# A change to a kernel

A Trainium2 kernel in raw Bass. Each change is traced through the code before it is run; then its result is given, and at the end why.

## The inputs

From the reference program:

~~~python
kernel_name = 'mk_conv_seq_d1_conv_nhwc128_r2_d59a15'
~~~

The reference program's inputs, by name, type and shape:

~~~text
x: float32 [32, 32, 32, 64]
L0_conv_ln1_g: float32 [64]
L0_conv_ln1_b: float32 [64]
L0_conv_qkv_w: float32 [64, 192]
L0_conv_qkv_b: float32 [192]
L0_conv_proj_w: float32 [64, 64]
L0_conv_proj_b: float32 [64]
L0_conv_rpb: float32 [225, 4]
L0_conv_ln2_g: float32 [64]
L0_conv_ln2_b: float32 [64]
L0_conv_fc1_w: float32 [64, 256]
L0_conv_fc1_b: float32 [256]
L0_conv_fc2_w: float32 [256, 64]
L0_conv_fc2_b: float32 [64]
~~~

## The kernel

This version passes the check below. Parts that the changes do not touch are left out, as marked.

~~~python
from contextlib import ExitStack
import numpy as np
import concourse.bass as bass
from concourse import mybir
F32, F32R, I32 = mybir.dt.float32, mybir.dt.float32r, mybir.dt.int32
ACT = mybir.ActivationFunctionType
ALU = mybir.AluOpType
AXX = mybir.AxisListType.X
P = 128
BATCH, SIDE, C = 32, 32, 64
WIN, SHIFT, HEADS = 8, 4, 4
HD = C // HEADS
N = WIN * WIN
FF = 4 * C
GI = P // SIDE
GROUPS = BATCH // GI
ROW = SIDE * C
PIECE = WIN * C
PIECES = ROW // PIECE
STEPS = 2 * GI
PAIRS = STEPS * GROUPS
BANK = 512
IMG = 4 * P
S = GROUPS * PIECES
# ... lines 25 to 31 stand in the diff
    at = np.stack(np.meshgrid(np.arange(WIN), np.arange(WIN), indexing="ij")).reshape(2, -1)
    rel = (at[:, :, None] - at[:, None, :]).transpose(1, 2, 0) + (WIN - 1)
    index = rel[..., 0] * (2 * WIN - 1) + rel[..., 1]
    return index[BY_COLUMN][:, BY_COLUMN]
def shift_masks():
    region = np.zeros((SIDE, SIDE), np.int32)
    parts = (slice(0, -WIN), slice(-WIN, -SHIFT), slice(-SHIFT, None))
    for a, hs in enumerate(parts):
        for b, ws in enumerate(parts):
            region[hs, ws] = 3 * a + b
    k = SIDE // WIN
    win = region.reshape(k, WIN, k, WIN).transpose(0, 2, 1, 3).reshape(k, k, N)[:, :, BY_COLUMN]
    out = np.zeros((2, N, 2, 2, N), np.float32)
    for v, wi in enumerate((0, k - 1)):
        for wj in range(k):
# ... lines 47 to 90 stand in the diff
            return ctx.enter_context(nc.sbuf_tensor(name, [P, *shape], dtype))
        def sem(name):
            return ctx.enter_context(nc.semaphore(name))
        def psum(name, banks):
            return ctx.enter_context(nc.psum_tensor(name, [P, banks * BANK], F32))
# ... lines 96 to 102 stand in the diff
        xT = [sb(f"xT{i}", GI * IMG) for i in range(2)]
        qT = [sb(f"qT{i}", IMG) for i in range(2)]
        kT = [sb(f"kT{i}", IMG) for i in range(2)]
        kX = [sb(f"kX{i}", 2, IMG) for i in range(2)]
        vX = [sb(f"vX{i}", 32, VW) for i in range(2)]
        probs = [sb(f"probs{i}", 2 * BANK) for i in range(4)]
# ... lines 109 to 115 stand in the diff
        stat_mean = sb("stat_mean", SIDE)
        stat_sq = sb("stat_sq", SIDE)
        stat_var = sb("stat_var", SIDE)
        stat_rstd = sb("stat_rstd", SIDE)
        minus_half = sb("minus_half", SIDE)
        one_over_c = sb("one_over_c", SIDE)
        eps = sb("eps", SIDE)
        ident = sb("ident", P)
        v_bias = sb("v_bias", P)
        y_bias = sb("y_bias", C)
        y_upper = sb("y_upper", C)
        pick = sb("pick", P)
        pick_r = sb("pick_r", P, dtype=F32R)
        y_rows = sb("y_rows", BANK, dtype=F32R)
        bias = sb("bias", 3, BANK)
        params = sb("params", sum(width for _, width in PARAM_COLUMNS))
        def param(name):
            at = 0
            for other, width in PARAM_COLUMNS:
                if other == name:
                    return params[:, at:at + width]
                at += width
# ... lines 138 to 144 stand in the diff
        w1 = sb("w1", FF)
        bqkv = sb("bqkv", 2)
        bf1 = sb("bf1", 2)
        xT2 = [sb(f"xT2_{i}", BANK) for i in range(2)]
        y2T = [sb(f"y2T{i}", BANK) for i in range(2)]
        hidden = [[probs[2 * i + half] for half in range(2)] for i in range(2)]
        xT2_bank = [scores[:, 0:BANK], scores[:, BANK:2 * BANK]]
        fc1_bank = [trans, outs2]
        fc2_bank, y2_bank = work
        x_loaded, params_in = [sem(f"x_loaded{i}") for i in range(2)], sem("params_in")
        pool_ready, zeroed, vX_zeroed = sem("pool_ready"), sem("zeroed"), sem("vX_zeroed")
        params_ready, bias_made = sem("params_ready"), sem("bias_made")
        y_bias_summed, y_bias_made = sem("y_bias_summed"), sem("y_bias_made")
        upper_made, rows_made = sem("upper_made"), sem("rows_made")
        w1_ready, biases_summed = sem("w1_ready"), sem("biases_summed")
        scores_ready, scores_taken = sem("scores_ready"), sem("scores_taken")
        negmax_ready, shifted, probs_ready = sem("negmax_ready"), sem("shifted"), sem("probs_ready")
# ... lines 162 to 169 stand in the diff
        ln_rstd, xn_ready = sem("ln_rstd"), sem("xn_ready")
        xT2_ready, xT2_copied = sem("xT2_ready"), sem("xT2_copied")
        fc1_ready, gelu_done = sem("fc1_ready"), sem("gelu_done")
        fc2_ready, y2T_copied = sem("fc2_ready"), sem("y2T_copied")
        y2_ready, out_ready, stored = sem("y2_ready"), sem("out_ready"), sem("stored")
        xn_v = xn[:, :].rearrange("q (p c w f) -> q p c w f", p=2, c=WIN, w=2)
        def first_half(G, i):
            before = (i - 1) % PIECES
            return (xn_v[:, before // 2, SHIFT:WIN, before % 2, :],
                    x[:, G * ROW + i * PIECE:][:, 0:SHIFT * C], i * WIN, SHIFT)
# ... lines 180 to 182 left out
        def halves(G, i):
            found = [first_half(G, i)] if i else []
# ... lines 185 to 195 left out
        def rows_of(hbm, g, c0=0, c1=SIDE):
            for a in range(GI):
                for r0, r1, s0 in ((0, SIDE - SHIFT, SHIFT), (SIDE - SHIFT, SIDE, 0)):
                    rows = hbm[g * GI + a:g * GI + a + 1, s0:s0 + r1 - r0, c0:c1]
                    yield (x[SIDE * a + r0:SIDE * a + r1, g * ROW + c0 * C:g * ROW + c1 * C],
                           rows.rearrange("o r c f -> (o r) (c f)"))
        @block.sync
        def _(sp):
            def load(g):
                if g >= 2:
                    sp.wait_ge(x_loaded[g % 2], 16 * COPIES * (g // 2))
                for dst, src in rows_of(x_d, g):
# ... lines 208 to 215 stand in the diff
                                     kT[par][C * (1 - w) + odd:C * (2 - w):2, :])\
                          .then_inc(kX_loaded[par], 16)
            load(0)
            sp.dma_start(params[:, :], params_d).then_inc(params_in, 16)
            load(1)
            sp.wait_ge(zeroed, 2)
# ... lines 222 to 228 stand in the diff
                if n >= 0 and s == 2 and g + 3 < GROUPS:
                    load(g + 3)
            stores = 0
            for g in range(GROUPS):
                last = g == GROUPS - 1
                for i in range(PIECES):
                    if i < PIECES - 1 and not last:
                        continue
                    sp.wait_ge(out_ready, PIECES * g + i + 1)
                    c0, c1 = (WIN * i, WIN * (i + 1)) if last else (0, SIDE)
                    for src, dst in rows_of(out_d, g, c0, c1):
                        sp.dma_start(dst, src).then_inc(stored, 16)
                        stores += 1
            sp.wait_ge(stored, 16 * stores)
        @block.gpsimd
        def _(pool):
# ... lines 245 to 247 left out
            nc.gpsimd.memset(ident[:, :], 0.0).then_inc(pool_ready, 1)
            pool.wait_ge(pool_ready, 1)
            nc.gpsimd.affine_select(out=ident[:, :], in_=ident[:, :], compare_op=ALU.not_equal,
                                    fill=1.0, base=0, pattern=[[-1, P]], channel_multiplier=1)\
# ... lines 252 to 254 left out
            def mean(sums, means, cols):
# ... lines 256 to 259 left out
            def rstd(u, j):
# ... lines 261 to 267 left out
            def centre(dst, src, c0, n):
                m = stat_mean[:, c0:c0 + n].unsqueeze(2).to_broadcast([P, n, C])
                return nc.gpsimd.tensor_tensor(dst, src.rearrange("q (a f) -> q a f", f=C), m, ALU.add)
            def scale(u, j):
# ... lines 272 to 274 left out
                nc.gpsimd.tensor_tensor(chunk, chunk, r, ALU.mult).then_inc(xn_ready, 1)
            def centre2(s):
                r = s % PIECES
                mean(S + s + 1, MEANS + s + 1, slice(r * WIN, (r + 1) * WIN))
                if s >= PIECES:
                    pool.wait_ge(xT2_ready, s - 3)
                centre(xn[:, r * PIECE:(r + 1) * PIECE].rearrange("q (a f) -> q a f", f=C),
                       x[:, s * PIECE:(s + 1) * PIECE], r * WIN, WIN).then_inc(ln_centred, 1)
            mean(PIECES, 1, slice(0, SIDE))
            centre(*first_half(0, 0))
            centre(*second_half(0, 0)).then_inc(ln_centred, 1)
            centre(*first_half(0, 1)).then_inc(ln_centred, 1)
            for j in range(PIECES):
# ... lines 288 to 294 stand in the diff
                for group, i in ln_at("scale", n):
                    scale(PIECES * group + i, i)
                for group, i in ln_at("mean", n):
                    if group < GROUPS:
                        a, b = ((0, 2), None, (2, 3), (3, 4))[i]
                        mean(PIECES * group + b, means_before(group, i), slice(a * WIN, b * WIN))
# ... lines 301 to 314 stand in the diff
                for group, j in ln_at("rstd", n):
                    rstd(PIECES * group + j, j)
            for n in range(PAIRS):
                shift_pair(n)
                norm(n)
            for s in range(S - 2):
                if s + 4 < S:
                    centre2(s + 4)
                if s + 3 >= PIECES and s + 3 < S:
                    rstd(S + s + 3, (s + 3) % PIECES)
        @block.vector
        def _(dve):
# ... lines 327 to 330 left out
            def square_sum(u, r):
                dve.wait_ge(ln_squares, u + 1)
                nc.vector.tensor_reduce(stat_sq[:, r * WIN:(r + 1) * WIN],
                                        squares[r % 2][:, :].rearrange("q (a f) -> q a f", f=C),
                                        AXX, ALU.add).then_inc(ln_sq, 1)
            def scale_rows(u, j):
# ... lines 337 to 339 left out
                nc.vector.tensor_tensor(chunk, chunk, r, ALU.mult).then_inc(xn_ready, 1)
# ... lines 341 to 349 left out
            done = nc.vector.memset(pick[32:33, :], 1.0)
            done.then_inc(zeroed, 1)
# ... lines 352 to 355 left out
            for half, i in ((second_half, 1), (first_half, 2), (second_half, 2), (first_half, 3),
                            (second_half, 3)):
                dst, src, c0, n = half(0, i)
                done = nc.vector.tensor_tensor(
                    dst, src.rearrange("q (a f) -> q a f", f=C),
                    stat_mean[:, c0:c0 + n].unsqueeze(2).to_broadcast([P, n, C]), ALU.add)
                if half == second_half and i > 1:
                    done.then_inc(ln_centred, 1)
# ... lines 364 to 370 left out
            dve.wait_ge(y_bias_summed, 1)
            nc.vector.tensor_tensor(y_bias[:, :], outs[:, 0:C], bproj[:, :], ALU.add)\
              .then_inc(y_bias_made, 1)
            for j in range(PIECES):
# ... lines 375 to 381 left out
                for at in ((0, 1), (2,))[j]:
                    nc.vector.tensor_tensor(
                        bias[:, at, :].rearrange("q (h p m) -> q h p m", h=HEADS, p=2), r, m,
                        ALU.add).then_inc(bias_made, 1)
            def make_rows():
# ... lines 387 to 399 left out
                nc.vector.tensor_scalar(w1[:, :], w1raw[:, :], gain[:, 1:2], None, ALU.mult)\
                  .then_inc(w1_ready, 1)
            dve.wait_ge(bias_made, 3)
            def bias_and_max(n):
                k = n % 2
                e = probs[n % 4]
                dve.wait_ge(scores_ready, n + 1)
                nc.vector.tensor_tensor(
                    e[:, :].rearrange("q (u a m) -> q a u m", u=2, a=2),
                    scores[:, :].rearrange("q (a u m) -> q a u m", a=2, u=2),
# ... lines 410 to 416 stand in the diff
                dve.wait_ge(outs_ready, n + 1)
                nc.vector.reciprocal(inverse[n % 2][:, :], o[:, :, HD]).then_inc(inverse_ready, 1)
                dve.wait_ge(inverse_ready, n + 1)
                nc.vector.tensor_tensor(o_rows[n % 2][:, :].rearrange("q (t d) -> q t d", d=HD),
                                        o[:, :, 0:HD],
                                        inverse[n % 2][:, :].unsqueeze(2).to_broadcast([P, 16, HD]),
                                        ALU.mult).then_inc(outs_taken, 1)
            def norm(n):
                for group, i in ln_at("square_sum", n):
                    square_sum(PIECES * group + i, i)
                for group, i in ln_at("sum", n):
                    if group == GROUPS:
                        sum2(i)
                        continue
                    if i == 0:
                        dve.wait_ge(x_loaded[group % 2], 16 * COPIES * (group // 2 + 1))
                        dve.wait_ge(ln_mean, means_before(group - 1, 3))
                    row_sum(x[:, group * ROW + i * PIECE:][:, 0:PIECE], i)
# ... lines 435 to 468 stand in the diff
                    dst = x[:, (s - 3) * PIECE:(s - 2) * PIECE]
                    nc.vector.tensor_tensor(dst, y2_bank[:, :], dst, ALU.add).then_inc(out_ready, 1)
                if s + 4 < S:
                    sum2(s + 4)
                if PIECES <= s + 2 < S:
                    scale_rows(S + s + 2, (s + 2) % PIECES)
                if PIECES <= s + 3 < S:
                    square_sum(S + s + 3, (s + 3) % PIECES)
        @block.scalar
        def _(act):
            def square(u, j, centred):
                act.wait_ge(ln_centred, centred)
                if u >= 2:
                    act.wait_ge(ln_sq, u - 1)
# ... lines 483 to 510 stand in the diff
            nc.scalar.activation(bqkv[:, 1:2], scores[:, 1:2], ACT.Copy).then_inc(params_ready, 1)
            nc.scalar.activation(v_bias[:, :], scores[:, 2:3].to_broadcast([P, P]), ACT.Copy)\
              .then_inc(params_ready, 1)
            nc.scalar.activation(bqkv[:, 0:1], scores[:, 0:1], ACT.Copy, scale=float(HD) ** -0.5)\
              .then_inc(params_ready, 1)
            nc.scalar.activation(bf1[:, :], scores[:, 3:5], ACT.Copy).then_inc(params_ready, 1)
# ... lines 517 to 523 left out
            def copy_trans(n):
                act.wait_ge(trans_ready, n + 1)
                nc.scalar.activation(probsT[n % 2][:, :], trans[:, :], ACT.Copy)\
                  .then_inc(trans_copied, 1)
            def copy_oT(n):
                act.wait_ge(oT_ready, n + 1)
                g, s = divmod(n, STEPS)
                dst = oT[g % 2][:, :].rearrange("q (a i r) -> q i a r", i=2 * STEPS, r=WIN)
                nc.scalar.activation(
                    dst[:, 2 * s:2 * s + 2],
                    outsT[:, 0:2 * P].rearrange("q (i a r) -> q i a r", i=2, r=WIN), ACT.Copy)\
                  .then_inc(oT_copied, 1)
            for n in range(PAIRS + TAIL):
                if n < PAIRS:
                    exp(n)
                for group, j in ln_at("square", n):
                    u = PIECES * group + j
# ... lines 541 to 553 stand in the diff
                  .then_inc(xT2_copied, 1)
            def gelu(s):
                for half in range(2):
                    act.wait_ge(fc1_ready, 2 * s + half + 1)
                    nc.scalar.activation(hidden[s % 2][half][:, :], fc1_bank[half][:, :],
                                         ACT.Gelu_apprx_tanh, bias=bf1[:, half:half + 1])\
# ... lines 560 to 565 left out
            for s in range(S + 1):
# ... lines 567 to 570 left out
                if PIECES <= s + 3 < S:
                    square(S + s + 3, (s + 3) % PIECES, S + s + 4)
                if s:
                    copy_y2T(s - 1)
        @block.tensor
        def _(pe):
# ... lines 577 to 626 stand in the diff
                mm(scores[:, t:t + 1], wraw[:, t, :], shift[:, 0:1], stop=False)
                mm(scores[:, t:t + 1], ident[:, :], bqkv_raw[:, t:t + 1], start=False)
            for t in range(2):
                mm(scores[:, 3 + t:4 + t], w1raw[0:C, t * P:(t + 1) * P], shift[0:C, 1:2], stop=False)
                done = mm(scores[:, 3 + t:4 + t], ident[:, :], bf1_raw[:, t:t + 1], start=False)
            done.then_inc(biases_summed, 1)
            def warm(n):
# ... lines 634 to 653 stand in the diff
                    for p in range(2):
                        at = (2 * k + u) * P + p * N
                        for w in range(2):
                            for hh in range(2):
                                rows = slice(32 * (2 * w + hh), 32 * (2 * w + hh + 1))
                                out = scores[w * N:(w + 1) * N, hh * BANK + u * 256:][:, 0:256]\
                                    .rearrange("q (h p m) -> q p h m", h=2, p=2)[:, p]
                                done = mm(out, qT[two][rows, at:at + N], kX[two][rows, :, at:at + N])
                done.then_inc(scores_ready, 1)
            def transpose_probs(n):
                pe.wait_ge(probs_ready, n + 1)
                if n:
                    pe.wait_ge(trans_copied, n)
                for t in range(8):
                    done = nc.tensor.transpose(trans[:, t * P:(t + 1) * P],
                                               probs[n % 4][:, t * P:(t + 1) * P], ident[:, :])
                done.then_inc(trans_ready, 1)
            def weigh(n):
                image, k = divmod(n, 2)
                if k == 0:
                    copied("V", image // GI, image % GI)
                pe.wait_ge(trans_copied, n + 1)
                if n:
                    pe.wait_ge(outs_taken, n)
                else:
                    pe.wait_ge(y_bias_made, 1)
                for u in range(2):
# ... lines 681 to 690 stand in the diff
                if n:
                    pe.wait_ge(oT_copied, n)
                for u in range(2):
                    done = nc.tensor.transpose(outsT[:, u * P:(u + 1) * P],
                                               o_rows[n % 2][:, u * P:(u + 1) * P], ident[:, :])
                done.then_inc(oT_ready, 1)
            def transpose_piece(s):
                pe.wait_ge(xn_ready, S + s + 1)
                if s >= 2:
                    pe.wait_ge(xT2_copied, s - 1)
                else:
                    pe.wait_ge(scores_taken, PAIRS)
                for k in range(4):
                    at = s % PIECES * PIECE + k * P
                    done = nc.tensor.transpose(xT2_bank[s % 2][:, k * P:(k + 1) * P],
                                               xn[:, at:at + P], ident[:, :])
                done.then_inc(xT2_ready, 1)
            score(0)
            for n in range(PAIRS + TAIL):
# ... lines 710 to 737 stand in the diff
                    if s:
                        pe.wait_ge(gelu_done, 2 * s - 1 + half)
                    for w in range(2):
                        rows = slice(C * w, C * (w + 1))
                        done = mm(fc1_bank[half][:, w * BANK:(w + 1) * BANK],
                                  w1[rows, half * P:(half + 1) * P], xT2[s % 2][rows, :])
                    done.then_inc(fc1_ready, 1)
            def fc2(s):
                if s:
                    pe.wait_ge(y2T_copied, s)
                for half in range(2):
                    pe.wait_ge(gelu_done, 2 * s + half + 1)
                    for w in range(2):
                        done = mm(fc2_bank[C * w:C * (w + 1), :], w2[:, half, :],
                                  hidden[s % 2][half][:, w * BANK:(w + 1) * BANK], start=half == 0,
                                  stop=half == 1)
                done.then_inc(fc2_ready, 1)
            def transpose_y2(s):
# ... lines 756 to 758 left out
                for k in range(4):
                    done = nc.tensor.transpose(y2_bank[:, k * P:(k + 1) * P],
                                               y2T[s % 2][:, k * P:(k + 1) * P], ident[:, :])
                done.then_inc(y2_ready, 1)
# ... lines 763 to 770 left out
                    transpose_y2(s - 2)
def pack_params(ln1_g, ln1_b, qkv_w, qkv_b, proj_w, proj_b, rpb, ln2_g, ln2_b, fc1_w, fc1_b, fc2_w,
                fc2_b):
    def twice(a):
        return np.concatenate([a, a])
    turns = np.arange(C).reshape(2, 2, HD).transpose(0, 2, 1).reshape(-1)
# ... lines 777 to 794 stand in the diff
    import concourse.bacc as bacc
    from concourse.bass_utils import run_bass_kernel_spmd
    x = np.ascontiguousarray(inputs["x"])
    params = pack_params(**{name.removeprefix("L0_conv_"): np.asarray(a)
                            for name, a in inputs.items() if name != "x"})
    nc = bacc.Bacc("TRN2", target_bir_lowering=False, num_devices=1)
# ... lines 801 to 806 left out
~~~

## The check

Each version is built for the chip and then run in the instruction-level simulator with its race detector on. The run must end, and the outputs must be finite and agree with the reference within bounds. A version can fail by a data race, a semaphore race, a deadlock, NaN or inf, wrong values, a read of memory that it has not written, or a refusal by the build. The simulator fills memory that was never written with NaN and refuses most reads of bytes that still belong to an earlier tile.

## Change 1, to the kernel above

~~~diff
--- before.py
+++ after.py
@@ -25,7 +25,6 @@
 EPS = 1e-5
 NEG = -1e9
 UPPER = -(1 << 12)
-TAIL = 3
 VW = 2 * (HD + 1)
 BY_COLUMN = np.arange(N).reshape(WIN, WIN).T.reshape(-1)
 def rel_pos_index():
@@ -47,44 +46,48 @@
             differ = win[wi, wj][:, None] != win[wi, wj][None, :]
             out[wj % 2, :, v, wj // 2, :] = np.where(differ, NEG, 0.0)
     return out.reshape(P, 2 * P)
+TR, PV, OUT = 1, 2, 3
+TAIL = OUT + 1
 def group_tasks(first, last):
-    tasks = [(1, "K", 2), (1, "Q", 2), (1, "V", 1), (3, "K", 3), (3, "Q", 3), (3, "V", 2), (5, "V", 3)]
+    tasks = [(1, "QK", 2), (1.5, "V", 1), (3, "QK", 3), (3.5, "V", 2), (5.5, "V", 3)]
     if not last:
-        xt, at = ((4, 5, 6, 6), 6.5) if first else ((2, 3, 4, 5), 5.5)
-        tasks += [(xt[j], "XT", j) for j in range(4)]
-        tasks += [(at, "K", GI), (at, "Q", GI), (7, "K", GI + 1), (7, "Q", GI + 1), (7, "V", GI)]
+        tasks += [(5, "XT", 0), (6, "XT", 1), (6.5, "QK", GI)] if first else \
+                 [(2, "XT", 0), (4, "XT", 1), (5, "QK", GI)]
+        tasks += [(7, "QK", GI + 1), (7.5, "V", GI)]
     if not first:
-        tasks += [(2.5, "Y", 0), (4.5, "Y", 1), (6.5, "Y", 2), (7.5, "Y", 3)]
-    rank = {"XT": 0, "K": 1, "Q": 1, "V": 2, "Y": 4}
-    return sorted(tasks, key=lambda task: (task[0], rank[task[1]]))
+        tasks += [(4.5, "Y", 0), (6.5, "Y", 1)]
+    return sorted(tasks)
 def all_tasks():
-    found = [(-1, "XT", 0, j) for j in range(4)] + [(-1, k, 0, 0) for k in "KQV"]
-    found += [(-1, k, 0, 1) for k in "KQ"]
+    found = [(-1, "XT", 0, 0), (-1, "XT", 0, 1), (-1, "QK", 0, 0), (-1, "V", 0, 0), (-1, "QK", 0, 1)]
     for g in range(GROUPS):
         for s, kind, i in group_tasks(g == 0, g == GROUPS - 1):
             of = g + 1 if kind == "XT" or i >= GI else g - 1 if kind == "Y" else g
             found.append((STEPS * g + s, kind, of, i % GI))
-    return found + [(PAIRS + 2.5, "Y", GROUPS - 1, j) for j in range(4)]
+    return found + [(PAIRS + OUT + 0.5, "Y", GROUPS - 1, w) for w in range(2)]
 TASKS = all_tasks()
-PLACE = {task[1:]: (t % 2, t // 2) for t, task in enumerate(TASKS)}
+BEFORE = {task[1:]: before[1:] for before, task in zip(TASKS, TASKS[1:])}
+COUNT = {task[1:]: sum(other[1] == task[1] for other in TASKS[:t + 1]) for t, task in enumerate(TASKS)}
 def tasks_at(n):
     return [task[1:] for task in TASKS if task[0] == n]
-LN_STEPS = {"sum": (-3, -3, -2, -1), "mean": (-3, None, -2, -1), "centre": (-3, -3, -2, -1),
-            "square": (-1, 0, 1, 2), "square_sum": (-1, 0, 1, 2), "rstd": (0, 1, 2, 3),
-            "scale": (1, 2, 3, 4)}
-LN_STEPS_FIRST = {"sum": (0, 0, 0, 1), "mean": (0, None, 1, 1), "centre": (0, 0, 1, 1),
-                  "square": (1, 1, 2, 2), "square_sum": (1, 2, 2, 3), "rstd": (2, 3, 3, 4),
+LN_STEPS = {"sum": (-4, -4, -3, -2), "mean": (-4, None, -3, -2), "centre": (-4, -4, -3, -2),
+            "square": (-2, -1, 0, 1), "square_sum": (-1, 0, 1, 2), "rstd": (-1, 0, 1, 2),
+            "scale": (0, 1, 2, 3)}
+LN_STEPS_FIRST = {"sum": (0, 0, 1, 1), "mean": (0, None, 1, 1), "centre": (0, 0, 1, 1),
+                  "square": (1, 2, 2, 3), "square_sum": (2, 3, 3, 4), "rstd": (2, 3, 3, 4),
                   "scale": (3, 4, 4, 5)}
+LN_STEPS_SECOND = {"sum": (-2, -2, -2, -1), "mean": (-2, None, -2, -1), "centre": (-2, -2, -2, -1),
+                   "square": (-1, -1, 0, 0), "square_sum": (0, 0, 1, 1), "rstd": (0, 0, 1, 1),
+                   "scale": (1, 1, 2, 2)}
 def ln_at(stage, n):
     found = []
     for group in range(1, GROUPS + 1):
-        steps = LN_STEPS_FIRST if group == 1 else LN_STEPS
+        steps = LN_STEPS_FIRST if group == 1 else LN_STEPS_SECOND if group == 2 else LN_STEPS
         found += [(group, i) for i, at in enumerate(steps[stage])
                   if at is not None and STEPS * (group - 1) + at == n]
     return found
 PARAM_COLUMNS = [("wqkv", 3 * P), ("gain", 2), ("shift", 2), ("bqkv", 3), ("bf1", 2), ("bproj", C),
-                 ("bf2", 1), ("rpb", HEADS * N), ("mask", 2 * P), ("wproj", P), ("w1", 2 * P),
-                 ("w2", 2 * C), ("proj", C)]
+                 ("bf2", 1), ("rpb", HEADS * N), ("mask", 2 * P), ("proj", C), ("w1", 2 * P),
+                 ("w2", 2 * C)]
 def build(nc, x_d, params_d, out_d):
     with ExitStack() as ctx:
         def sb(name, *shape, dtype=F32):
@@ -96,7 +99,8 @@
         scores = psum("scores", 2)
         trans = psum("trans", 2)
         outs2 = psum("outs", 2)
-        work = [psum(f"work{i}", 1) for i in range(2)]
+        work2 = psum("work", 2)
+        work = [work2[:, 0:BANK], work2[:, BANK:2 * BANK]]
         outs, outsT = outs2[:, 0:BANK], outs2[:, BANK:2 * BANK]
         x = sb("x", GROUPS * ROW)
         xn = sb("xn", ROW)
@@ -109,7 +113,7 @@
         probsT = [sb(f"probsT{i}", 2 * BANK) for i in range(2)]
         o_rows = [sb(f"o_rows{i}", 2 * P) for i in range(2)]
         oT = [sb(f"oT{i}", GI * IMG) for i in range(2)]
-        negmax = [sb(f"negmax{i}", 16) for i in range(2)]
+        negmax = [sb(f"negmax{i}", 16) for i in range(4)]
         inverse = [sb(f"inverse{i}", 16) for i in range(2)]
         squares = [sb(f"squares{i}", PIECE) for i in range(2)]
         stat_sum = sb("stat_sum", SIDE)
@@ -138,7 +142,7 @@
         wraw = param("wqkv").rearrange("q (t o) -> q t o", t=3)
         w1raw = param("w1")
         w2 = param("w2").rearrange("q (t o) -> q t o", t=2)
-        wproj, rpb, mask = param("wproj"), param("rpb"), param("mask")
+        rpb, mask = param("rpb"), param("mask")
         gain, shift, bqkv_raw, bf1_raw = (param(k) for k in ("gain", "shift", "bqkv", "bf1"))
         bproj, bf2, proj = param("bproj"), param("bf2"), param("proj")
         wqkv = sb("wqkv", 3, P)
@@ -162,8 +166,10 @@
         trans_ready, trans_copied = sem("trans_ready"), sem("trans_copied")
         outs_ready, inverse_ready, outs_taken = sem("outs_ready"), sem("inverse_ready"), sem("outs_taken")
         oT_ready, oT_copied = sem("oT_ready"), sem("oT_copied")
-        work_ready = [sem(f"work_ready{i}") for i in range(2)]
-        work_taken = [sem(f"work_taken{i}") for i in range(2)]
+        work_ready = {kind: sem(f"{kind}_ready") for kind in ("XT", "QK", "V", "Y")}
+        xT_copied, k_copied, q_copied = sem("xT_copied"), sem("k_copied"), sem("q_copied")
+        v_copied, y_added = sem("v_copied"), sem("y_added")
+        work_taken = {"XT": xT_copied, "QK": q_copied, "V": v_copied, "Y": y_added}
         kX_loaded = [sem(f"kX_loaded{i}") for i in range(2)]
         ln_sum, ln_mean, ln_centred = sem("ln_sum"), sem("ln_mean"), sem("ln_centred")
         ln_squares, ln_sq, ln_var = sem("ln_squares"), sem("ln_sq"), sem("ln_var")
@@ -208,8 +214,7 @@
                     sp.dma_start(dst, src).then_inc(x_loaded[g % 2], 16)
             def spread_keys(of, i):
                 par = i % 2
-                b, before = PLACE["K", of, i]
-                sp.wait_ge(work_taken[b], before + 1)
+                sp.wait_ge(k_copied, COUNT["QK", of, i])
                 for w in range(2):
                     for odd in range(2):
                         sp.dma_start(kX[par][C * w + odd:C * (w + 1):2, odd, :],
@@ -222,7 +227,7 @@
             for n in range(-1, PAIRS):
                 g, s = divmod(n, STEPS)
                 for kind, of, i in tasks_at(n) + tasks_at(n + 0.5):
-                    if kind == "K":
+                    if kind == "QK":
                         spread_keys(of, i)
                 if n < 0:
                     load(2)
@@ -288,7 +293,7 @@
                 rstd(j, j)
             def shift_pair(n):
                 pool.wait_ge(negmax_ready, n + 1)
-                top = negmax[n % 2][:, :].unsqueeze(2).to_broadcast([P, 16, N])
+                top = negmax[n % 4][:, :].unsqueeze(2).to_broadcast([P, 16, N])
                 e = probs[n % 4][:, :].rearrange("q (a m) -> q a m", m=N)
                 nc.gpsimd.tensor_tensor(e, e, top, ALU.add).then_inc(shifted, 1)
             def norm(n):
@@ -301,14 +306,11 @@
                 for group, i in ln_at("centre", n):
                     if group == GROUPS:
                         if i == 0:
-                            for j in range(PIECES):
-                                b, before = PLACE["XT", GROUPS - 1, j]
-                                pool.wait_ge(work_ready[b], before + 1)
+                            pool.wait_ge(work_ready["XT"], COUNT["XT", GROUPS - 1, 1])
                         centre2(i)
                         continue
-                    for j in ((0, 1), (), (2,), (3,))[i]:
-                        b, before = PLACE["XT", group - 1, j]
-                        pool.wait_ge(work_ready[b], before + 1)
+                    if i in (0, 2):
+                        pool.wait_ge(work_ready["XT"], COUNT["XT", group - 1, i // 2])
                     for half in halves(group, i):
                         done = centre(*half)
                     done.then_inc(ln_centred, 1)
@@ -410,7 +412,7 @@
                     bias[:, k:k + 2, :].rearrange("q u (a m) -> q a u m", a=2), ALU.add)\
                   .then_inc(scores_taken, 1)
                 dve.wait_ge(scores_taken, n + 1)
-                nc.vector.tensor_reduce(negmax[n % 2][:, :], e[:, :].rearrange("q (a m) -> q a m", m=N),
+                nc.vector.tensor_reduce(negmax[n % 4][:, :], e[:, :].rearrange("q (a m) -> q a m", m=N),
                                         AXX, ALU.max, negate=True).then_inc(negmax_ready, 1)
             def divide(n):
                 o = outs[:, 0:16 * (HD + 1)].rearrange("q (t d) -> q t d", d=HD + 1)
@@ -435,34 +437,32 @@
             def sum2(s):
                 dve.wait_ge(ln_mean, MEANS + max(s - 3, 0))
                 row_sum(x[:, s * PIECE:(s + 1) * PIECE], s % PIECES)
-            def add_y(of, j):
-                b, before = PLACE["Y", of, j]
-                dve.wait_ge(work_ready[b], before + 1)
-                w, c0 = j // 2, (j % 2) * SHIFT
-                src = work[b][:, :].rearrange("q (c p f) -> q c p f", c=4, p=2)
+            def add_y(of, w):
+                dve.wait_ge(work_ready["Y"], COUNT["Y", of, w])
                 rows = x[:, of * ROW:(of + 1) * ROW]
-                if (w, c0) != (1, SHIFT):
-                    col = WIN * w + c0 + SHIFT
-                    dst = rows.rearrange("q (p c f) -> q c p f", p=2, f=C)[:, col:col + SHIFT]
-                    nc.vector.tensor_tensor(dst, src, dst, ALU.add).then_inc(work_taken[b], 1)
+                if w == 0:
+                    dst = rows.rearrange("q (p c) -> q p c", p=2)[:, :, SHIFT * C:SHIFT * C + PIECE]
+                    src = work2[:, :].rearrange("q (p c) -> q p c", p=2)
+                    nc.vector.tensor_tensor(dst, src, dst, ALU.add).then_inc(y_added, 1)
                     return
-                for p, col in ((0, 2 * WIN), (1, 0)):
-                    dst = rows[:, col * C:(col + SHIFT) * C].rearrange("q (c f) -> q c f", f=C)
-                    done = nc.vector.tensor_tensor(dst, src[:, :, p, :], dst, ALU.add)
-                done.then_inc(work_taken[b], 1)
+                for bank, c0, col, n in ((0, 0, WIN + SHIFT, WIN), (1, 0, SIDE - SHIFT, SHIFT),
+                                         (1, SHIFT, 0, SHIFT)):
+                    dst = rows[:, col * C:(col + n) * C]
+                    done = nc.vector.tensor_tensor(dst, work[bank][:, c0 * C:(c0 + n) * C], dst,
+                                                   ALU.add)
+                done.then_inc(y_added, 1)
             for n in range(PAIRS + TAIL):
                 if n < PAIRS:
                     bias_and_max(n)
-                if 0 <= n - 2 < PAIRS:
-                    divide(n - 2)
+                if 0 <= n - OUT < PAIRS:
+                    divide(n - OUT)
                 norm(n)
                 if n == 0:
                     make_rows()
                 for kind, of, i in tasks_at(n + 0.5):
                     if kind == "Y":
                         add_y(of, i)
-            for b in range(2):
-                dve.wait_ge(work_taken[b], sum(PLACE[task[1:]][0] == b for task in TASKS))
+            dve.wait_ge(y_added, COUNT["Y", GROUPS - 1, 1])
             for s in range(S + 3):
                 if s >= 3:
                     dve.wait_ge(y2_ready, s - 2)
@@ -483,28 +483,27 @@
                 nc.scalar.activation(squares[j % 2][:, :], xn[:, j * PIECE:(j + 1) * PIECE], ACT.Square,
                                      scale=float(C) ** -0.5).then_inc(ln_squares, 1)
             def take(kind, of, i):
-                b, before = PLACE[kind, of, i]
-                act.wait_ge(work_ready[b], before + 1)
-                src, par = work[b], i % 2
+                par = i % 2
+                act.wait_ge(work_ready[kind], COUNT[kind, of, i])
                 if kind == "XT":
-                    p, c0 = i // 2, i % 2 * 4
                     dst = xT[of % 2][:, :].rearrange("q (i p c r) -> q p c i r", p=2, r=WIN, c=WIN)
-                    done = nc.scalar.activation(
-                        dst[:, p, c0:c0 + 4],
-                        src[:, :].rearrange("q (c i r) -> q c i r", c=4, r=WIN), ACT.Copy)
-                elif kind == "Q":
-                    done = nc.scalar.activation(qT[par][:, :], src[:, :], ACT.Identity,
-                                                bias=bqkv[:, 0:1], scale=float(HD) ** -0.5)
-                elif kind == "K":
-                    done = nc.scalar.activation(kT[par][:, :], src[:, :], ACT.Identity,
-                                                bias=bqkv[:, 1:2])
+                    nc.scalar.activation(dst[:, i],
+                                         work2[:, :].rearrange("q (c i r) -> q c i r", c=WIN, r=WIN),
+                                         ACT.Copy).then_inc(xT_copied, 1)
+                elif kind == "QK":
+                    nc.scalar.activation(kT[par][:, :], work[1], ACT.Identity, bias=bqkv[:, 1:2])\
+                      .then_inc(k_copied, 1)
+                    nc.scalar.activation(qT[par][:, :], work[0], ACT.Identity, bias=bqkv[:, 0:1],
+                                         scale=float(HD) ** -0.5).then_inc(q_copied, 1)
                 elif kind == "V":
                     for p in range(2):
                         half = slice(N * p, N * (p + 1))
+                        src = work2[half, :].rearrange("q (w a) -> q w a", w=2)[:, :, 0:4 * C]
+                        dst = vX[par][half, :, (HD + 1) * p:(HD + 1) * p + HD]
                         done = nc.scalar.activation(
-                            vX[par][half, :, (HD + 1) * p:(HD + 1) * p + HD],
-                            src[half, :].rearrange("q (a d) -> q a d", d=HD), ACT.Copy)
-                done.then_inc(work_taken[b], 1)
+                            dst.rearrange("q (w a) d -> q w a d", w=2),
+                            src.rearrange("q w (a d) -> q w a d", d=HD), ACT.Copy)
+                    done.then_inc(v_copied, 1)
             for j in range(PIECES):
                 square(j, j, PIECES)
             act.wait_ge(biases_summed, 1)
@@ -541,13 +540,13 @@
                     square(u, j, u + 1 if group == GROUPS else PIECES * group + CENTRED[j])
                 for kind, of, i in tasks_at(n):
                     take(kind, of, i)
-                if n < PAIRS:
-                    copy_trans(n)
+                if 0 <= n - TR < PAIRS:
+                    copy_trans(n - TR)
+                if 0 <= n - OUT < PAIRS:
+                    copy_oT(n - OUT)
                 for kind, of, i in tasks_at(n + 0.5):
                     if kind != "Y":
                         take(kind, of, i)
-                if 0 <= n - 2 < PAIRS:
-                    copy_oT(n - 2)
             def copy_xT2(s):
                 act.wait_ge(xT2_ready, s + 1)
                 nc.scalar.activation(xT2[s % 2][:, :], xT2_bank[s % 2], ACT.Copy)\
@@ -577,50 +576,50 @@
             def mm(out, lhsT, rhs, start=True, stop=True):
                 return nc.tensor.matmul(out, lhsT, rhs, start=start, stop=stop)
             def copied(kind, of, i):
-                b, before = PLACE[kind, of, i]
-                pe.wait_ge(work_taken[b], before + 1)
-            def free(b, before):
-                if before:
-                    pe.wait_ge(work_taken[b], before)
-            def queries_and_keys(of, i):
-                places = [PLACE[kind, of, i] for kind in "QK"]
-                if i == 0:
-                    for j in range(4):
-                        copied("XT", of, j)
-                for b, before in places:
-                    free(b, before)
-                for w in range(2):
-                    rows = slice(C * w, C * (w + 1))
-                    for t, (b, _) in enumerate(places):
-                        half = w if t == 0 else 1 - w
-                        done = mm(work[b][C * half:C * (half + 1), :], wqkv[rows, t, C * w:C * (w + 1)],
-                                  xT[of % 2][rows, i * IMG:(i + 1) * IMG])
-                        if w:
-                            done.then_inc(work_ready[b], 1)
+                pe.wait_ge(work_taken[kind], COUNT[kind, of, i])
             def fill(kind, of, i):
-                b, before = PLACE[kind, of, i]
-                out = work[b]
-                free(b, before)
+                if (kind, of, i) in BEFORE:
+                    copied(*BEFORE[kind, of, i])
                 if kind == "XT":
-                    pe.wait_ge(xn_ready, PIECES * of + i + 1)
-                    for k in range(4):
-                        jj = 4 * i + k
-                        done = nc.tensor.transpose(out[:, k * P:(k + 1) * P],
-                                                   xn[:, jj * P:(jj + 1) * P], ident[:, :])
+                    for half in range(2):
+                        pe.wait_ge(xn_ready, PIECES * of + 2 * i + half + 1)
+                        for k in range(4):
+                            jj = 8 * i + 4 * half + k
+                            done = nc.tensor.transpose(work[half][:, k * P:(k + 1) * P],
+                                                       xn[:, jj * P:(jj + 1) * P], ident[:, :])
+                elif kind == "QK":
+                    if i == 0:
+                        copied("XT", of, 1)
+                    for w in range(2):
+                        rows = slice(C * w, C * (w + 1))
+                        for t in range(2):
+                            half = w if t == 0 else 1 - w
+                            done = mm(work[t][C * half:C * (half + 1), :],
+                                      wqkv[rows, t, C * w:C * (w + 1)],
+                                      xT[of % 2][rows, i * IMG:(i + 1) * IMG])
                 elif kind == "V":
-                    for k in range(4):
-                        at = i * IMG + k * P
-                        done = mm(out[:, k * P:(k + 1) * P], xT[of % 2][:, at:at + P], wqkv[:, 2, :])
+                    for wi in range(4):
+                        for p in range(2):
+                            at = i * IMG + wi * P + p * N
+                            for w in range(2):
+                                rows = slice(C * w, C * (w + 1))
+                                done = mm(work[w][N * p:N * (p + 1), wi * C:(wi + 1) * C],
+                                          xT[of % 2][rows, at:at + N], wqkv[rows, 2, C * w:C * (w + 1)])
                 elif kind == "Y":
                     if i == 0:
                         pe.wait_ge(rows_made, 2)
                         pe.wait_ge(oT_copied, STEPS * (of + 1))
-                    mm(out[:, :], pick_r[:, :], y_rows[:, :], stop=False)
-                    for k in range(4):
-                        jj = 4 * i + k
-                        done = mm(out[:, k * P:(k + 1) * P], oT[of % 2][:, jj * P:(jj + 1) * P],
-                                  wproj[:, :], start=False, stop=k == 3)
-                done.then_inc(work_ready[b], 1)
+                    for p in range(2):
+                        mm(work[p], pick_r[:, :], y_rows[:, :], stop=False)
+                    for c in range(WIN):
+                        for half in range(2):
+                            at = (WIN * i + c) * P + half * C
+                            for p in range(2):
+                                rows = slice(C * p, C * (p + 1))
+                                done = mm(work[p][C * half:C * (half + 1), c * C:(c + 1) * C],
+                                          oT[of % 2][rows, at:at + C], proj[rows, :], start=False,
+                                          stop=c == WIN - 1)
+                done.then_inc(work_ready[kind], 1)
             pe.wait_ge(params_in, 16)
             pe.wait_ge(pool_ready, 2)
             for t in range(3):
@@ -634,20 +633,17 @@
                 for _ in range(n):
                     mm(trans[:, 0:BANK], ident[:, :], params[:, 0:BANK])
             pe.wait_ge(params_ready, 5)
-            mm(outs[:, 0:C], v_bias[:, :], proj[:, :]).then_inc(y_bias_summed, 1)
+            mm(outs[:, 0:C], v_bias[0:C, :], proj[0:C, :]).then_inc(y_bias_summed, 1)
             for kind, of, i in tasks_at(-1):
-                if kind == "Q":
-                    queries_and_keys(of, i)
-                elif kind != "K":
-                    if kind == "XT":
-                        warm(2 if i == 0 else 1)
-                    fill(kind, of, i)
+                if kind == "XT":
+                    warm(2)
+                fill(kind, of, i)
             def score(n):
                 image, k = divmod(n, 2)
                 two = image % 2
                 if k == 0:
                     pe.wait_ge(kX_loaded[two], 16 * KX_DMAS * (image // 2 + 1))
-                    copied("Q", image // GI, image % GI)
+                    copied("QK", image // GI, image % GI)
                 if n:
                     pe.wait_ge(scores_taken, n)
                 for u in range(2):
@@ -681,10 +677,10 @@
                     for h in range(HEADS):
                         for w in range(2):
                             at = (u * HEADS + h) * P + w * N
-                            row = ((2 * k + u) * 2 + w) * HEADS + h
-                            to = (u * HEADS + h) * VW
-                            done = mm(outs[w * N:(w + 1) * N, to:to + VW],
-                                      probsT[n % 2][:, at:at + N], vX[image % 2][:, row, :])
+                            row = (w * 4 + 2 * k + u) * HEADS + h
+                            out = outs[w * N:(w + 1) * N, u * HEADS * VW:(u + 1) * HEADS * VW]\
+                                .rearrange("q (p h d) -> q p h d", p=2, h=HEADS)[:, :, h]
+                            done = mm(out, probsT[n % 2][:, at:at + N], vX[image % 2][:, row, :])
                 done.then_inc(outs_ready, 1)
             def transpose_o(n):
                 pe.wait_ge(outs_taken, n + 1)
@@ -710,28 +706,21 @@
                 if n + 1 < PAIRS:
                     score(n + 1)
                 for kind, of, i in tasks_at(n):
-                    if kind == "Q":
-                        queries_and_keys(of, i)
-                    elif kind in ("XT", "V"):
-                        fill(kind, of, i)
-                if 0 <= n - 1 < PAIRS:
-                    weigh(n - 1)
-                if n < PAIRS:
-                    transpose_probs(n)
-                if 0 <= n - 2 < PAIRS:
-                    transpose_o(n - 2)
+                    fill(kind, of, i)
+                if 0 <= n - PV < PAIRS:
+                    weigh(n - PV)
+                if 0 <= n - TR < PAIRS:
+                    transpose_probs(n - TR)
+                if 0 <= n - OUT < PAIRS:
+                    transpose_o(n - OUT)
                 for kind, of, i in tasks_at(n + 0.5):
-                    if kind == "Q":
-                        queries_and_keys(of, i)
-                    elif kind == "Y":
-                        fill(kind, of, i)
+                    fill(kind, of, i)
                 if n in (PAIRS, PAIRS + 1):
                     transpose_piece(n - PAIRS)
             pe.wait_ge(w1_ready, 1)
             pe.wait_ge(trans_copied, PAIRS)
             pe.wait_ge(oT_copied, PAIRS)
-            for b in range(2):
-                pe.wait_ge(work_taken[b], sum(PLACE[task[1:]][0] == b for task in TASKS))
+            copied("Y", GROUPS - 1, 1)
             def fc1(s):
                 pe.wait_ge(xT2_copied, s + 1)
                 for half in range(2):
@@ -777,18 +766,16 @@
     order = np.stack([turns, turns, np.arange(C)]) + C * np.arange(3)[:, None]
     qkv_w, qkv_b = qkv_w[:, order.reshape(-1)], qkv_b[order.reshape(-1)]
     wqkv = np.zeros((2, C, 3, 2, C), np.float32)
-    wproj = np.zeros((HEADS, 2, HD, 2, C), np.float32)
     for k in range(2):
         wqkv[k, :, :, k] = qkv_w.reshape(C, 3, C)
-        wproj[:, k, :, k] = proj_w.reshape(HEADS, HD, C)
     columns = {
-        "wqkv": wqkv.reshape(P, 3 * P), "w1": twice(fc1_w), "wproj": wproj.reshape(P, P),
+        "wqkv": wqkv.reshape(P, 3 * P), "w1": twice(fc1_w), "proj": twice(proj_w),
         "w2": fc2_w.reshape(2, P, C).transpose(1, 0, 2).reshape(P, 2 * C),
         "gain": twice(np.stack([ln1_g, ln2_g], 1)), "shift": twice(np.stack([ln1_b, ln2_b], 1)),
         "bqkv": twice(qkv_b.reshape(3, C).T), "bf1": fc1_b.reshape(2, P).T,
         "bproj": np.tile(proj_b, (P, 1)), "bf2": twice(fc2_b[:, None]),
         "rpb": twice(rpb[rel_pos_index()].transpose(0, 2, 1).reshape(N, HEADS * N)),
-        "mask": shift_masks(), "proj": np.concatenate([proj_w, np.zeros((C, C), np.float32)]),
+        "mask": shift_masks(),
     }
     return np.ascontiguousarray(np.concatenate([columns[name] for name, _ in PARAM_COLUMNS], 1))
 def kernel(**inputs):
~~~

### Trace

1. Hunks in order.
- Constants: TAIL becomes OUT+1=4; TR, PV, OUT = 1, 2, 3.
- Task tables: kinds XT (2 per group), QK, V, Y (2 per group); PLACE becomes BEFORE and COUNT; LN_STEPS shift, LN_STEPS_SECOND is new.
- PARAM_COLUMNS: wproj removed, proj moved.
- PSUM: work becomes slices of the 2-bank work2.
- negmax: 2 to 4 buffers.
- Semaphores: work_ready per kind; xT_copied, k_copied, q_copied, v_copied, y_added.
- SP: spread_keys waits on k_copied.
- Pool: negmax index, XT waits in centre.
- DVE: add_y over two banks, divide(n-OUT).
- ACT: take, copy_trans(n-TR), copy_oT(n-OUT).
- PE: fill, y_bias matmul, outs layout, loop order.
- pack_params: proj = twice(proj_w).

2. Sizes. GI=4, GROUPS=8, STEPS=8, PAIRS=64. PSUM: scores 2, trans 2, outs 2, work2 2 = 8 banks, unchanged. negmax adds 128 bytes per partition while wproj frees 512.

3. Task order. Group 0: QK2@1, V1@1.5, QK3@3, V2@3.5, XT0@5, V3@5.5, XT1@6, QK4@6.5, QK5@7, V4@7.5. Middle: QK2@1, V1@1.5, XT0@2, QK3@3, V2@3.5, XT1@4, Y0@4.5, QK4@5, V3@5.5, Y1@6.5, QK5@7, V4@7.5. The final Y0 and Y1 sit at 67.5, and range(68) reaches n=67. Every task is emitted by PE in the TASKS order.

4. Can a fill overwrite a bank still being read? `copied(*BEFORE[kind, of, i])` waits for the preceding task's consumer, so work2 has one owner. For QK that wait is q_copied only, while K reads work[1]. K is issued before Q on ACT, and the Trainium skill calls the ScalarE queue strict FIFO; the skill also warns that queue order is not data visibility for dependent operands. Here the K read precedes the Q read in that FIFO, and the next QK fill cannot start before Q completes. The same holds for V's two activations and for w=1's three DVE adds, whose last carries the increment. Closed.

5. Layout of XT and V. XT i writes blocks jj=8i+4half+k into work[half]; work2 columns are (c,i,r), and dst[:, i] is [c,i,r] of p=i: equal shapes 8x16x8. V writes work[w][64p.., wi*64..]; the copy places (w, wi, h) at vX row 16w+4wi+h. weigh reads `row = (w * 4 + 2 * k + u) * HEADS + h`, the same row.

6. Layout of outs. VW=34; a u block is 136 = (p 2, h 4, d 17). `[:, :, h]` is [64,2,17] against a moving row of 34, order (p,d) in vX. divide sees t = 8u+4p+h, so o_rows block u has channel 64p+16h+d. After the transpose these are oT partitions 64p+16h+d, matching proj's rows under twice(proj_w). The output is 3-D and rhs 2-D with 34 elements each; would the builder refuse? Element counts agree; the Trainium skill does not say that dims must match. This is a residual risk, not a finding.

7. Y. `at = (WIN * i + c) * P + half * C` reads 64 tokens; out work[p][64half.., 64c..]. The pick matmul opens the whole bank first, and the rest use start=False, so columns accumulate. Row tile p always writes bank p, so the skill's warning on different row tiles in one bank is respected. add_y w=0: columns 16p+4+c. w=1: p=0 gives 12..19; p=1 gives 28..31 and then 0..3. This equals 16p+8w+c+4 modulo 32. Closed.

8. The bias matmul. proj's lower half is no longer zero; `v_bias[0:C, :], proj[0:C, :]` contracts 64 rows only. Correct.

9. Buffer reuse with the deeper pipeline.
- probs[n%4]: bias_and_max(n) waits for score(n), issued at PE step n-1; transpose_probs(n-4) was at n-3.
- negmax[n%4]: the same chain covers shift_pair(n-4). With two buffers n-2 would not be covered by that chain, since transpose_probs(n-2) comes at n-1 after score(n).
- probsT: copy_trans(n) waits for transpose_probs(n) at PE n+1, after weigh(n-2) at step n.
- o_rows: divide(n) waits for weigh(n) at n+2; transpose_o(n-2) was at n+1.
- oT: Y of group g-1 runs at 8g+4.5 and 8g+6.5; its buffer is next written from 8(g+1)+3.
Matmuls complete in program order per the Trainium skill, so these PE increments carry the older reads.

10. vX and keys. V2 at 3.5 follows weigh(1) at 3; V3 at 5.5 follows weigh(3) at 5; V4 at 7.5 follows weigh(5) at 7; V1 of the next group at 9.5 follows weigh(7) at 9. QK2 at 1 follows score(1) at step 0 and QK3 at 3 follows score(3) at step 2; QK4 at 5 (6.5 in group 0) follows score(5) at step 4; QK5 at 7 follows score(7) at step 6. kT's older DMA is covered because score waited on kX_loaded before that fill. score(8) at PE step 7 needs QK4 from 6.5, earlier on PE, ACT and SP.

11. xn reuse. Group G centres i=0,1 (p=0) at 8(G-2)+4, waiting for XT0 of G-1; i=2 waits for XT1 at the next step. The printed first_half for i=1 and i=2 touches before=0 and 1, both p=0; i=2's other half is p=1. The rest of halves is left out. Group 2 uses step 6: XT1 of group 1 is at PE step 6, fed by scales at 3,4,4,5. Group 8 waits for XT1 of group 7 at step 52.

12. Layer-norm cycles. Group 1: square 2 at ACT step 2 waits for ln_sq from square_sum 0 at DVE step 2, which needs square 0 from step 1. Second group: square 2 at 8 waits for square_sum 0 at DVE 8, needing square 0 at 7. DVE reaches it through divide(5), whose weigh(5) is at PE 7. Scale of group 2 ends at 10 and group 3 sums at 12; middle groups end at +3 and the next starts at +4, so the stat tiles do not overlap. CENTRED's value is left out.

13. Deadlock at one step. score(n+1) needs DVE bias_and_max(n); weigh(n-2) needs copy_trans(n-2) at ACT n-1 and divide(n-3) at DVE n; transpose_o(n-3) needs that divide. ACT copy_trans(n-1) needs PE step n. add_y is last on DVE, and QK@5 needs Y0@4.5. At 67.5 Y1 waits for Y0's add, with oT_copied 64 reached at ACT n=66. No cycle.

14. Tail. fc2_bank and y2_bank are work slices; `copied("Y", GROUPS - 1, 1)` waits for the last add. trans and outs are freed by trans_copied and oT_copied at 64.

15. Weighing. No certain fault follows from any step. The riskiest new access is PE's overwrite of the shared work2 pair, closed by `copied(*BEFORE[kind, of, i])`; the mixed-rank matmul output and unseen CENTRED remain as doubt. The forecast is a pass.

Verdict before the run: it passes the check (chance of passing: 77 in 100).

### Result

The version passed the check. It also gave the right result on a Trainium2 chip.

## Why change 1 passed

A near version failed with a data race:

~~~text
RaceCondition: Single-core race (core 0)
WRITE(negmax0) without proper synchronization with prior op READ(negmax0) which is Pool instruction #25, but this WRITE is only synchronized with Pool instructions through #24.
Prior Instruction I-419 :  PL TensorTensor wait:S[negmax_ready]>=1 out=[dt.float32@probs0_set:[[1024, 128], [1, 1024]]] in=[dt.float32@probs0_set:[[1024, 128], [1, 1024]], dt.float32@negmax0_set:[[16, 128], [1, 16], [0, 64]]] op=AluOpType.add  update:S[shifted]++1
[cut]
~~~

From that version to this one:

~~~diff
--- before.py
+++ after.py
@@ -114,5 +114,5 @@
         o_rows = [sb(f"o_rows{i}", 2 * P) for i in range(2)]
         oT = [sb(f"oT{i}", GI * IMG) for i in range(2)]
-        negmax = [sb(f"negmax{i}", 16) for i in range(2)]
+        negmax = [sb(f"negmax{i}", 16) for i in range(4)]
         inverse = [sb(f"inverse{i}", 16) for i in range(2)]
         squares = [sb(f"squares{i}", PIECE) for i in range(2)]
@@ -294,5 +294,5 @@
             def shift_pair(n):
                 pool.wait_ge(negmax_ready, n + 1)
-                top = negmax[n % 2][:, :].unsqueeze(2).to_broadcast([P, 16, N])
+                top = negmax[n % 4][:, :].unsqueeze(2).to_broadcast([P, 16, N])
                 e = probs[n % 4][:, :].rearrange("q (a m) -> q a m", m=N)
                 nc.gpsimd.tensor_tensor(e, e, top, ALU.add).then_inc(shifted, 1)
@@ -413,5 +413,5 @@
                   .then_inc(scores_taken, 1)
                 dve.wait_ge(scores_taken, n + 1)
-                nc.vector.tensor_reduce(negmax[n % 2][:, :], e[:, :].rearrange("q (a m) -> q a m", m=N),
+                nc.vector.tensor_reduce(negmax[n % 4][:, :], e[:, :].rearrange("q (a m) -> q a m", m=N),
                                         AXX, ALU.max, negate=True).then_inc(negmax_ready, 1)
             def divide(n):
~~~

The easiest place to break is the reuse of `negmax`. In the old order PE ran `transpose_probs(n)` at step n, so by the time `score(n+2)` was issued at step n+1 the Pool shift of pair n had been waited for through `probs_ready`. With TR = 1, `transpose_probs(n - TR)` runs `transpose_probs(n)` at the end of step n+1, after `score(n+2)`. DVE's `bias_and_max(n+2)` waits only for `scores_ready` and its own `scores_taken`; the chain behind them through PE's transposes reaches `transpose_probs(n-1)`, hence Pool's shift n-1, not shift n.

With two buffers, pair n+2 writes the `negmax` that shift n may still read. The near version's message says this: a write of `negmax0` is ordered only through Pool instruction #24, while the reader is #25, the add that waits `S[negmax_ready]>=1`, which is shift 0. The writer is cut; it is likely the `tensor_reduce` of pair 2.

The lines `negmax[n % 4]` move the reuse to pair n+4. `score(n+4)` is issued at step n+3, after `transpose_probs(n+1)` at step n+2, so shift n is covered. `probs[n % 4]` already had that distance. The rule comes from the code's waits and the message.

The trace in hindsight. The forecast was right. Step 9 decided it: it named the two-buffer hazard and the chain that closes four. Recounted, `score(n+4)` stands at step n+3, two steps after `transpose_probs(n)` at n+1, so its numbers hold.

Step 12's "the next starts at +4, so the stat tiles do not overlap" holds. LN_STEPS counts from STEPS*(group-1): scale ends at +3 and the next sum is at 8-4 = +4; group 2 scales end at 8+2 = 10 and group 3 sums start at 16-4 = 12, as it says; for group 1 the last scale is 5 and group 2 sums start at 8-2 = 6. It omitted that last case, which is as tight as the middle groups and holds too. 

The run settles step 6's doubt over the reshaped matmul output. Steps 11 and 12 rested partly on left-out lines.

To carry over. When a pipeline stage whose wait indirectly released a buffer is moved a step later, recount for each rotating buffer which reader the next writer's wait chain still reaches, and compare that with the number of buffers.
